# A change to a kernel

A Trainium2 kernel in raw Bass. Each change is traced through the code before it is run; then its result is given, and at the end why.

## The inputs

From the reference program:

~~~python
kernel_name = 'mk_seq_postln_d1_jaxref_r8_ce12b5'
_drawn_inputs = setup_inputs
def setup_inputs(seed: int=0):
    np.random.seed(seed)
    _w = jnp.asarray
    def _L0_attn_setup():
        import jax, jax.numpy as jnp
        import numpy as np
        LN_EPS = 1e-05
        DENOM_EPS = 1e-06
        NUM_HEADS = 16
        def _layer_norm(x, gamma, beta):
            mu = jnp.mean(x, axis=-1, keepdims=True)
            var = jnp.mean(jnp.square(x - mu), axis=-1, keepdims=True)
            return (x - mu) * jax.lax.rsqrt(var + LN_EPS) * gamma + beta
        key = jax.random.key(seed)
        k1, k2, k3 = jax.random.split(key, 3)
        B, L, D = (4, 512, 128)
        x = jax.random.normal(k1, (B, L, D), dtype=jnp.float32)
        gamma = jnp.ones((D,), dtype=jnp.float32)
        beta = jnp.zeros((D,), dtype=jnp.float32)
        Wqkv = jax.random.normal(k2, (D, 3 * D), dtype=jnp.float32) / np.sqrt(D)
        Wout = jax.random.normal(k3, (D, D), dtype=jnp.float32) / np.sqrt(D)
        return {'x': x, 'gamma': gamma, 'beta': beta, 'Wqkv': Wqkv, 'Wout': Wout}
    _L0_attn_in = _L0_attn_setup()
    def _L0_ffn_setup():
        import jax, jax.numpy as jnp
        import numpy as np
        B, S, D, E, F = (2, 256, 128, 14, 256)
        key = jax.random.key(seed)
        k = jax.random.split(key, 4)
        h = jax.random.normal(k[0], (B, S, D), dtype=jnp.float32)
        router_w = jax.random.normal(k[1], (D, E), dtype=jnp.float32) * 0.02
        w1 = jax.random.uniform(k[2], (E, D, F), dtype=jnp.float32, minval=-1.0, maxval=1.0) * float(np.sqrt(6.0 / D))
        w2 = jax.random.uniform(k[3], (E, F, D), dtype=jnp.float32, minval=-1.0, maxval=1.0) * float(np.sqrt(6.0 / F))
        b1 = jnp.zeros((E, F), dtype=jnp.float32)
        b2 = jnp.zeros((E, D), dtype=jnp.float32)
        return {'h': h, 'router_w': router_w, 'w1': w1, 'b1': b1, 'w2': w2, 'b2': b2}
    _L0_ffn_in = _L0_ffn_setup()
    _d = {'L0_attn_x': _L0_attn_in['x'], 'L0_attn_gamma': _L0_attn_in['gamma'], 'L0_attn_beta': _L0_attn_in['beta'], 'L0_attn_Wqkv': _L0_attn_in['Wqkv'], 'L0_attn_Wout': _L0_attn_in['Wout'], 'L0_ffn_router_w': _L0_ffn_in['router_w'], 'L0_ffn_w1': _L0_ffn_in['w1'], 'L0_ffn_b1': _L0_ffn_in['b1'], 'L0_ffn_w2': _L0_ffn_in['w2'], 'L0_ffn_b2': _L0_ffn_in['b2']}
    _x0 = _d['L0_attn_x']
    _d['L0_attn_x'] = jax.random.normal(jax.random.fold_in(jax.random.key(seed), 1), (2, 1024, 128), dtype=_x0.dtype)
    del _x0
    return _d
def setup_inputs(seed=0):
    import zlib
    import numpy as np
    out = dict(_drawn_inputs(seed))
    spreads = {'L0_attn_gamma': (1.0, 0.6),
     'L0_attn_beta': (0.0, 0.1),
     'L0_ffn_b1': (0.0, 0.784),
     'L0_ffn_b2': (0.0, 0.769)}
    factors = {}
    for name, (base, spread) in spreads.items():
        noise = np.random.default_rng([zlib.crc32(name.encode()), seed]).standard_normal(out[name].shape)
        drawn = base * np.exp(spread * noise) if base else spread * noise
        out[name] = jnp.asarray(drawn.astype(out[name].dtype))
    for name, factor in factors.items():
        out[name] = (out[name] * factor).astype(out[name].dtype)
    return out
~~~

## The kernel

This version passes the check below.

~~~python
from contextlib import ExitStack
import concourse.bass as bass
from concourse import mybir
F32 = mybir.dt.float32
BF16 = mybir.dt.bfloat16
F16 = mybir.dt.float16
I32 = mybir.dt.int32
ALU = mybir.AluOpType
ACT = mybir.ActivationFunctionType
AX = mybir.AxisListType.X
P = 128
D = 128
H, HD = 16, 8
E, F = 14, 256
B, S = 2, 1024
NT = B * S // P
C = 4
NC = NT // C
CB = NC // B
JB = S // P
FC = F // P
ROW = D + 1
WB = F + FC
LN_EPS = 1e-5
DENOM_EPS = 1e-6
U = 4
NP = NT + E - 1
TE = NT + 1
GROUPS = [(0, 4), (4, 8), (8, 12), (12, 14), (14, 15), (15, 16)]
KNOWN = "count() gives the number of experts that begin at or before a step, at most E - 1"
def done_after(j):
    return j - (E - 1) if 0 <= j - (E - 1) < NT else None
def group_of(t):
    return [start <= t < end for start, end in GROUPS].index(True)
def applied_at(j):
    first = [end - 1 + (E - 1) + 1 for start, end in GROUPS]
    return [t for t in range(NT) if first[group_of(t)] + (t - GROUPS[group_of(t)][0]) // 2 == j]
def build(nc, x, gamma, beta, wqkv, wout, router_w, w1, b1, w2, b2, out):
    with ExitStack() as ctx:
        def sb(name, shape, dt=F32):
            return ctx.enter_context(nc.sbuf_tensor(name, shape, dt))
        def ps(name, shape):
            return ctx.enter_context(nc.psum_tensor(name, shape, F32))
        def sem(name):
            return ctx.enter_context(nc.semaphore(name))
        x1_rows = nc.dram_tensor("x1_rows", [B * S, ROW], F32, kind="Internal").ap()
        out_rows = out.rearrange("b s d -> (b s) d")
        ident = sb("ident", [P, P])
        before = sb("before", [P, P], BF16)
        ones = sb("ones", [P, P], BF16)
        head_mask = sb("head_mask", [P, H])
        prio_i = sb("prio_i", [P, E], I32)
        prio = sb("prio", [P, E])
        step_i = sb("step_i", [P, E], I32)
        step_e = sb("step_e", [P, E])
        far = sb("far", [P, E])
        slot_i = sb("slot_i", [P, NT], I32)
        slot_no = sb("slot_no", [P, NT])
        col_i = sb("col_i", [P, P], I32)
        col_no = sb("col_no", [P, P], BF16)
        token_i = sb("token_i", [P, NT], I32)
        token_no = sb("token_no", [P, NT])
        wqkv_sb = sb("wqkv_sb", [P, 3 * D])
        wout_sb = sb("wout_sb", [P, D])
        rw_sb = sb("rw_sb", [P, E])
        vec_rows = sb("vec_rows", [E * FC + 2, P])
        vec_cols = sb("vec_cols", [P, E * FC + 2])
        w1_sb = sb("w1_sb", [P, E, WB])
        w2_sb = sb("w2_sb", [P, E, FC, D])
        b2_rows = sb("b2_rows", [E, D])
        b2_rest = sb("b2_rest", [E, 2, D])
        b2_part = sb("b2_part", [E, 3, D], BF16)
        b2_k = sb("b2_k", [P, E * D], BF16)
        x_sb = sb("x_sb", [P, NT, D])
        stats = sb("stats", [P, NT, 6])
        mv = sb("mv", [P, NT, 2])
        stats2 = sb("stats2", [P, NT, 6])
        mv2 = sb("mv2", [P, NT, 2])
        ve = sb("ve", [P, NT])
        ve2 = sb("ve2", [P, NT])
        rstd = sb("rstd", [P, NT])
        shift = sb("shift", [P, NT])
        rstd2 = sb("rstd2", [P, NT])
        exponent = sb("exponent", [P, C])
        xn = sb("xn", [P, NT, D])
        xn_t = sb("xn_t", [P, NT, P])
        q_exp = sb("q_exp", [P, NT * P])
        q_pos = sb("q_pos", [P, NT * P])
        q_t = sb("q_t", [P, NT, P])
        k_parts = sb("k_parts", [P, 2 * NT, D])
        k_exp, k_pos = k_parts[:, 0:NT, :], k_parts[:, NT:2 * NT, :]
        k_sb = sb("k_sb", [P, NT, D])
        v_sb = sb("v_sb", [P, NT, D + 1])
        kv_h = sb("kv_h", [P, B, D + H])
        den = sb("den", [P, C, H])
        rden = sb("rden", [P, C, H])
        att = sb("att", [P, NT, D])
        att_t = sb("att_t", [P, NT, P])
        pre = sb("pre", [P, NT, D])
        rows = sb("rows", [P, NT, ROW])
        x1_t = sb("x1_t", [P, NT, P])
        top = sb("top", [P, NT])
        is_top = sb("is_top", [P, C, E])
        ranked = sb("ranked", [P, C, E])
        first = sb("first", [P, NT])
        chosen = sb("chosen", [P, NT, E], BF16)
        lower = sb("lower", [P, NT, E], BF16)
        below = sb("below", [P, NT, E])
        e_exp = sb("e_exp", [P, NT, E])
        e_sum = sb("e_sum", [P, NT])
        place_m = sb("place_m", [P, NT, E])
        place_i = sb("place_i", [P, NT], I32)
        tile_i = sb("tile_i", [P, NT], I32)
        spot = sb("spot", [P, NT])
        in_tile = sb("in_tile", [P, NT, NT])
        ids = sb("ids", [P, NT, NT], F16)
        at_spot = sb("at_spot", [P, NT, P], BF16)
        source = sb("source", [P, NT], I32)
        begin_i = sb("begin_i", [P, E], I32)
        btile_i = sb("btile_i", [P, E], I32)
        begun = sb("begun", [P, E])
        count = sb("count", [P, 1])
        step_row = sb("step_row", [1, 32], I32)
        after_b = sb("after_b", [P, NT, E + 1])
        owner = sb("owner", [P, NT, E])
        share = sb("share", [P, NT, E])
        acc = sb("acc", [P, NT, ROW])
        xs_t = sb("xs_t", [P, NT, P])
        w1_cur = sb("w1_cur", [P, U, WB])
        hid = sb("hid", [P, U, FC, P])
        res = k_parts[:, 0:NT, :]
        st3 = sb("st3", [P, NT, 6])
        mv3 = sb("mv3", [P, NT, 2])
        ve3 = sb("ve3", [P, NT])
        rstd3 = sb("rstd3", [P, NT])
        ps_t = ps("ps_t", [P, C, P])
        ps_q = ps("ps_q", [P, C * P])
        ps_kv = ps("ps_kv", [P, C, 2 * D])
        ps_acc = ps("ps_acc", [P, 512])
        ps_num = ps("ps_num", [P, 2, 512])
        ps_o = ps("ps_o", [P, C, P])
        ps_kvh = ps_acc[:, 0:D + 1]
        ps_vec = ps_acc[:, 0:E * FC + 2]
        num_v = ps_num[:, :, 0:2 * (D + H)].rearrange("p b (i n) -> p b i n", i=2)
        def ps_lg(c):
            bank = ps_kv[:, 0, :] if c % 2 else ps_q
            return bank[:, 0:C * E].rearrange("p (i e) -> p i e", e=E)
        ps_rank = ps_acc[:, 0:TE * E].rearrange("p (t e) -> p t e", e=E)
        ps_src = ps_o[:, 0, 0:NT]
        ps_row = ps_t[0:1, 1, 0:32]
        ps_xt = [ps_t[:, 0, :], ps_q[:, 0:P]]
        ps_h = [ps_kv[:, 0, :].rearrange("p (c n) -> p c n", c=FC), ps_kv[:, 2, :].rearrange("p (c n) -> p c n", c=FC)]
        ps_y = [ps_num[:, 0, 0:D], ps_num[:, 1, 0:D]]
        x_in = [sem(f"x_in{c}") for c in range(NC)]
        vec_in, wqkv_in, wout_in, rw_in = sem("vec_in"), sem("wqkv_in"), sem("wout_in"), sem("rw_in")
        w1_in, w2_in, b2_in, b2k_in = sem("w1_in"), sem("w2_in"), sem("b2_in"), sem("b2k_in")
        pool_c = sem("pool_c")
        v_ones = sem("v_ones")
        vec_ps, vec_ok, b1_ok = sem("vec_ps"), sem("vec_ok"), sem("b1_ok")
        consts_ok = sem("consts_ok")
        b2_split, b2k_zero = sem("b2_split"), sem("b2k_zero")
        dve_s = sem("dve_s")
        ve_ok, rstd_ok = sem("ve_ok"), sem("rstd_ok")
        ve2_ok, rstd2_ok = sem("ve2_ok"), sem("rstd2_ok")
        ve3_ok, rstd3_ok = sem("ve3_ok"), sem("rstd3_ok")
        shift_ok = sem("shift_ok")
        xn_ok = sem("xn_ok")
        xt_ps, xt_ok = sem("xt_ps"), sem("xt_ok")
        q_ps, kv_ps = sem("q_ps"), sem("kv_ps")
        q_act, k_act, v_ok = sem("q_act"), sem("k_act"), sem("v_ok")
        q_ok, k_ok = sem("q_ok"), sem("k_ok")
        kvh_ps, kvh_ok = sem("kvh_ps"), sem("kvh_ok")
        num_ps, att_ok = sem("num_ps"), sem("att_ok")
        at_ps, at_ok = sem("at_ps"), sem("at_ok")
        wo_ps, pre_ok = sem("wo_ps"), sem("pre_ok")
        x1_ok, x1t_ps, x1t_ok = sem("x1_ok"), sem("x1t_ps"), sem("x1t_ok")
        lg_ps, chosen_ok, lower_ok = sem("lg_ps"), sem("chosen_ok"), sem("lower_ok")
        below_ok, eexp_ok = sem("below_ok"), sem("eexp_ok")
        weight_ok = sem("weight_ok")
        rk_ps, ids_ok, spot_ok = sem("rk_ps"), sem("ids_ok"), sem("spot_ok")
        src_ps, source_ok = sem("src_ps"), sem("source_ok")
        count_ok, row_ps, steps_ok = sem("count_ok"), sem("row_ps"), sem("steps_ok")
        x1_out = sem("x1_out")
        acc_in = [sem(f"acc_in{t}") for t in range(NT)]
        share_ok = sem("share_ok")
        px_ps, px_ok = sem("px_ps"), sem("px_ok")
        h_ps, hid_ok, y_ps, y_free = sem("h_ps"), sem("hid_ok"), sem("y_ps"), sem("y_free")
        y_ok, st3_ok, mv3_ok = sem("y_ok"), sem("st3_ok"), sem("mv3_ok")
        w1_cur_in = [sem(f"w1_cur_in{k}") for k in range(U)]
        out_in = sem("out_in")
        block = ctx.enter_context(nc.Block())
        N_CONSTS = 7
        (P_IDENT0, P_IDENT, P_BEF0, P_BEFORE, P_ONES, P_HM0, P_HM1, P_HEAD, P_PRIO, P_STEP, P_SLOT, P_COL,
         P_TOKENS, P_EXPONENT) = range(1, 15)
        def experts(engine):
            return nc.values_load_multi_w_load_instructions(step_row[0:1, 0:NP], engines=[engine.engine],
                                                            min_val=0, max_val=E - 1,
                                                            skip_runtime_bounds_check_because=KNOWN)[1]
        def tile_of(j, e):
            return nc.s_assert_within(j - e[j], max(0, j - (E - 1)), min(j, NT - 1),
                                      skip_runtime_bounds_check_because=KNOWN)
        @block.sync
        def _(sp):
            def load_x(c):
                b, h = c // CB, c % CB
                src = x[b].rearrange("(p j) d -> p j d", j=JB)[:, C * h:C * h + C, :]
                sp.dma_start(x_sb[:, C * c:C * c + C, :], src).then_inc(x_in[c], 16)
            load_x(0)
            load_x(1)
            load_x(2)
            load_x(3)
            sp.dma_start(wout_sb[:], wout).then_inc(wout_in, 16)
            sp.dma_start(rw_sb[:], router_w).then_inc(rw_in, 16)
            sp.dma_start(w1_sb[:, :, 0:F], w1.rearrange("e d f -> d e f")).then_inc(w1_in, 16)
            sp.dma_start(w2_sb[:], w2.rearrange("e (c f) d -> f e c d", f=P)).then_inc(w2_in, 16)
            sp.wait_ge(b2_split, 1)
            sp.wait_ge(b2k_zero, 1)
            for i in range(3):
                sp.dma_start(b2_k[i:i + 1, :], b2_part[:, i, :]).then_inc(b2k_in, 16)
            def store_x1(c):
                b, h = c // CB, c % CB
                sp.wait_ge(x1_ok, c + 1)
                sp.wait_ge(weight_ok, c + 1)
                dst = x1_rows.rearrange("(b p j) d -> b p j d", b=B, j=JB)[b][:, C * h:C * h + C, :]
                sp.dma_start(dst, rows[:, C * c:C * c + C, :]).then_inc(x1_out, 16)
            def load_w1(j):
                if j >= U:
                    sp.wait_ge(hid_ok, 2 * (j - U) + 2)
                sp.dma_start(w1_cur[:, j % U, :],
                             w1_sb[:, bass.ds(e[j], 1), :].rearrange("p a n -> p (a n)")).then_inc(w1_cur_in[j % U], 16)
            for c in range(NC):
                store_x1(c)
            sp.wait_ge(w1_in, 16)
            sp.wait_ge(b1_ok, 1)
            sp.wait_ge(steps_ok, 1)
            e = experts(sp)
            for j in range(NP):
                load_w1(j)
            sp.wait_ge(out_in, 16 * NT)
        @block.gpsimd
        def _(pool):
            pool.memset(ident[:], 0.0).then_inc(pool_c, 1)
            pool.wait_ge(pool_c, P_IDENT0)
            pool.affine_select(out=ident[:], in_=ident[:], compare_op=ALU.not_equal, fill=1.0, base=0,
                               pattern=[[-1, P]], channel_multiplier=1).then_inc(pool_c, 1)
            pool.memset(before[:], 1.0).then_inc(pool_c, 1)
            pool.wait_ge(pool_c, P_BEF0)
            pool.affine_select(out=before[:], in_=before[:], compare_op=ALU.is_gt, fill=0.0, base=0,
                               pattern=[[1, P]], channel_multiplier=-1).then_inc(pool_c, 1)
            pool.memset(ones[:], 1.0).then_inc(pool_c, 1)
            pool.memset(head_mask[:], 1.0).then_inc(pool_c, 1)
            pool.wait_ge(pool_c, P_HM0)
            pool.affine_select(out=head_mask[:], in_=head_mask[:], compare_op=ALU.is_ge, fill=0.0, base=0,
                               pattern=[[-HD, H]], channel_multiplier=1).then_inc(pool_c, 1)
            pool.wait_ge(pool_c, P_HM1)
            pool.affine_select(out=head_mask[:], in_=head_mask[:], compare_op=ALU.is_ge, fill=0.0, base=HD - 1,
                               pattern=[[HD, H]], channel_multiplier=-1).then_inc(pool_c, 1)
            pool.iota(prio_i[:], pattern=[[-1, E]], base=E, channel_multiplier=0).then_inc(pool_c, 1)
            pool.iota(step_i[:], pattern=[[-1, E]], base=0, channel_multiplier=1).then_inc(pool_c, 1)
            pool.iota(slot_i[:], pattern=[[P, NT]], base=0, channel_multiplier=1).then_inc(pool_c, 1)
            pool.iota(col_i[:], pattern=[[1, P]], base=0, channel_multiplier=0).then_inc(pool_c, 1)
            for b in range(B):
                t = pool.iota(token_i[:, b * JB:(b + 1) * JB], pattern=[[1, JB]], base=b * S, channel_multiplier=JB)
            t.then_inc(pool_c, 1)
            pool.memset(v_sb[:, :, D:D + 1], 1.0).then_inc(v_ones, 1)
            pool.memset(exponent[:], -0.5).then_inc(pool_c, 1)
            def power(out_, in_, done):
                pool.tensor_tensor(out_, in_, exponent[:, 0:in_.shape[1]], ALU.pow).then_inc(done, 1)
            def rstd_1(c):
                pool.wait_ge(ve_ok, c + 1)
                power(rstd[:, C * c:C * c + C], ve[:, C * c:C * c + C], rstd_ok)
            def rstd_2(c):
                pool.wait_ge(ve2_ok, c + 1)
                power(rstd2[:, C * c:C * c + C], ve2[:, C * c:C * c + C], rstd2_ok)
            def norm1(c):
                pool.wait_ge(x_in[c], 16)
                pool.wait_ge(shift_ok, c)
                for t in range(C * c, C * c + C):
                    pool.tensor_scalar(xn[:, t, :], x_sb[:, t, :], rstd[:, t:t + 1], shift[:, t:t + 1],
                                       ALU.mult, ALU.add).then_inc(xn_ok, 1)
            pool.wait_ge(pool_c, P_EXPONENT)
            rstd_1(0)
            rstd_1(1)
            norm1(1)
            rstd_1(2)
            norm1(2)
            rstd_1(3)
            norm1(3)
            rstd_2(0)
            rstd_2(1)
            rstd_2(2)
            rstd_2(3)
            last_token = pool.to_reg(B * S - 1)
            pool.wait_ge(x1_out, 16 * NC)
            pool.wait_ge(source_ok, 1)
            for t in range(NT):
                pool.indirect_dma_start(acc[:, t, :], None, x1_rows,
                                        bass.IndirectOffsetOnAxis(ap=source[:, t:t + 1], axis=0),
                                        bounds_check=last_token, oob_is_err=False).then_inc(acc_in[t], 16)
            stored = 0
            for j in range(NP + 3):
                for g, (start, end) in enumerate(GROUPS):
                    if done_after(j) == end - 1:
                        pool.wait_ge(ve3_ok, g + 1)
                        power(rstd3[:, start:end], ve3[:, start:end], rstd3_ok)
                for t in applied_at(j):
                    stored += 1
                    pool.wait_ge(y_ok, stored)
                    pool.indirect_dma_start(out_rows, bass.IndirectOffsetOnAxis(ap=source[:, t:t + 1], axis=0),
                                            res[:, t, :], None, bounds_check=last_token,
                                            oob_is_err=False).then_inc(out_in, 16)
        @block.scalar
        def _(act):
            act.dma_start(vec_rows[0:E * FC, :], b1.rearrange("e (c f) -> (e c) f", c=FC)).then_inc(vec_in, 16)
            act.dma_start(vec_rows[E * FC:E * FC + 1, :], gamma.rearrange("(a d) -> a d", a=1)).then_inc(vec_in, 16)
            act.dma_start(vec_rows[E * FC + 1:E * FC + 2, :], beta.rearrange("(a d) -> a d", a=1)).then_inc(vec_in, 16)
            act.dma_start(wqkv_sb[:], wqkv).then_inc(wqkv_in, 16)
            act.dma_start(b2_rows[:], b2).then_inc(b2_in, 16)
            def xt(c):
                act.wait_ge(xt_ps, c + 1)
                act.activation(xn_t[:, C * c:C * c + C, :], ps_t[:], ACT.Identity, bias=vec_cols[:, E * FC + 1:E * FC + 2],
                               scale=vec_cols[:, E * FC:E * FC + 1]).then_inc(xt_ok, 1)
            def q(c):
                act.wait_ge(q_ps, c + 1)
                act.activation(q_exp[:, c * C * P:(c + 1) * C * P], ps_q[:], ACT.Exp).then_inc(q_act, 1)
                act.activation(q_pos[:, c * C * P:(c + 1) * C * P], ps_q[:], ACT.Relu).then_inc(q_act, 1)
            def kv(c):
                act.wait_ge(kv_ps, c + 1)
                act.activation(k_exp[:, C * c:C * c + C, :], ps_kv[:, :, 0:D], ACT.Exp).then_inc(k_act, 1)
                act.activation(k_pos[:, C * c:C * c + C, :], ps_kv[:, :, 0:D], ACT.Relu).then_inc(k_act, 1)
                act.copy(v_sb[:, C * c:C * c + C, 0:D], ps_kv[:, :, D:2 * D]).then_inc(v_ok, 1)
            def at(c):
                act.wait_ge(at_ps, c + 1)
                act.copy(att_t[:, C * c:C * c + C, :], ps_o[:]).then_inc(at_ok, 1)
            def x1t(c):
                act.wait_ge(x1t_ps, c + 1)
                act.copy(x1_t[:, C * c:C * c + C, :], ps_t[:]).then_inc(x1t_ok, 1)
            def eexp(c):
                act.wait_ge(below_ok, c + 1)
                act.activation(e_exp[:, C * c:C * c + C, :], below[:, C * c:C * c + C, :], ACT.Exp).then_inc(eexp_ok, 1)
            act.preload_act_table(ACT.Exp)
            act.wait_ge(vec_ok, 1)
            xt(0)
            xt(1)
            q(0)
            kv(0)
            xt(2)
            q(1)
            kv(1)
            xt(3)
            q(2)
            at(0)
            kv(2)
            at(1)
            q(3)
            kv(3)
            x1t(0)
            x1t(1)
            eexp(0)
            at(2)
            eexp(1)
            at(3)
            x1t(2)
            x1t(3)
            eexp(2)
            eexp(3)
            def tile_t(t):
                act.wait_ge(px_ps, t + 1)
                act.copy(xs_t[:, t, :], ps_xt[t % 2]).then_inc(px_ok, 1)
            def gelu(j, k):
                act.wait_ge(h_ps, j + 1)
                for c in range(FC):
                    act.activation(hid[:, k, c, :], ps_h[j % 2][:, c, :], ACT.Gelu,
                                   bias=w1_cur[:, k, F + c:F + c + 1]).then_inc(hid_ok, 1)
            act.preload_act_table(ACT.Gelu)
            tile_t(0)
            tile_t(1)
            gelu(0, 0)
            for j in range(NP - 1):
                if j + 2 < NT:
                    tile_t(j + 2)
                gelu(j + 1, (j + 1) % U)
        @block.vector
        def _(dve):
            links = [0]
            def link(ins):
                links[0] += 1
                ins.then_inc(dve_s, 1)
                dve.wait_ge(dve_s, links[0])
            def step(ins):
                links[0] += 1
                ins.then_inc(dve_s, 1)
                return links[0]
            def after(n):
                dve.wait_ge(dve_s, n)
            dve.wait_ge(pool_c, P_TOKENS)
            dve.tensor_copy(prio[:], prio_i[:]).then_inc(consts_ok, 1)
            dve.tensor_copy(slot_no[:], slot_i[:]).then_inc(consts_ok, 1)
            dve.tensor_copy(col_no[:], col_i[:]).then_inc(consts_ok, 1)
            dve.tensor_copy(token_no[:], token_i[:]).then_inc(consts_ok, 1)
            dve.tensor_scalar(far[:], step_i[:], float(NT - 1), float(4 * NT), ALU.is_ge,
                              ALU.mult).then_inc(consts_ok, 1)
            dve.memset(after_b[:, :, E:E + 1], 0.0).then_inc(consts_ok, 1)
            dve.wait_ge(consts_ok, N_CONSTS - 1)
            dve.tensor_tensor(step_e[:], far[:], step_i[:], ALU.add).then_inc(consts_ok, 1)
            def stats1(c):
                dve.wait_ge(x_in[c], 16)
                ts = range(C * c, C * c + C)
                for t in ts:
                    last = dve.bn_stats(stats[:, t, :], x_sb[:, t, :])
                link(last)
                for t in ts:
                    last = dve.bn_aggr(mv[:, t, :], stats[:, t, :])
                link(last)
                dve.tensor_scalar(ve[:, C * c:C * c + C], mv[:, C * c:C * c + C, 1], LN_EPS, None,
                                  ALU.add).then_inc(ve_ok, 1)
            def shift1(c):
                o = slice(C * c, C * c + C)
                dve.wait_ge(rstd_ok, c + 1)
                dve.scalar_tensor_tensor(out=shift[:, o], in0=mv[:, o, 0], scalar=-1.0, in1=rstd[:, o],
                                         op0=ALU.mult, op1=ALU.mult).then_inc(shift_ok, 1)
            stats1(0)
            stats1(1)
            dve.wait_ge(rstd_ok, 1)
            for t in range(C):
                dve.tensor_scalar(xn[:, t, :], x_sb[:, t, :], mv[:, t, 0:1], rstd[:, t:t + 1],
                                  ALU.subtract, ALU.mult).then_inc(xn_ok, 1)
            shift1(1)
            dve.wait_ge(vec_ps, 1)
            dve.tensor_copy(vec_cols[:], ps_vec).then_inc(vec_ok, 1)
            stats1(2)
            dve.wait_ge(b2_in, 16)
            link(dve.tensor_copy(b2_part[:, 0, :], b2_rows[:]))
            link(dve.tensor_tensor(b2_rest[:, 0, :], b2_rows[:], b2_part[:, 0, :], ALU.subtract))
            link(dve.tensor_copy(b2_part[:, 1, :], b2_rest[:, 0, :]))
            link(dve.tensor_tensor(b2_rest[:, 1, :], b2_rest[:, 0, :], b2_part[:, 1, :], ALU.subtract))
            dve.tensor_copy(b2_part[:, 2, :], b2_rest[:, 1, :]).then_inc(b2_split, 1)
            dve.memset(b2_k[:].bitcast(I32), 0).then_inc(b2k_zero, 1)
            def elu_q(c):
                o = slice(c * C * P, (c + 1) * C * P)
                dve.wait_ge(q_act, 2 * c + 2)
                dve.scalar_tensor_tensor(out=q_t[:, C * c:C * c + C, :].rearrange("p i n -> p (i n)"), in0=q_exp[:, o],
                                         scalar=1.0, in1=q_pos[:, o], op0=ALU.min, op1=ALU.add).then_inc(q_ok, 1)
            def elu_k(c):
                o = slice(C * c, C * c + C)
                dve.wait_ge(k_act, 2 * c + 2)
                dve.scalar_tensor_tensor(out=k_sb[:, o, :], in0=k_exp[:, o, :], scalar=1.0, in1=k_pos[:, o, :],
                                         op0=ALU.min, op1=ALU.add).then_inc(k_ok, 1)
            def heads(b):
                dve.wait_ge(kvh_ps, b + 1)
                dve.wait_ge(pool_c, P_HEAD)
                dve.tensor_tensor(kv_h[:, b, 0:D].rearrange("p (h e) -> p h e", e=HD),
                                  ps_kvh[:, 0:D].rearrange("p (h e) -> p h e", e=HD),
                                  head_mask[:].unsqueeze(2).to_broadcast([P, H, HD]), ALU.mult).then_inc(kvh_ok, 1)
                dve.tensor_scalar(kv_h[:, b, D:D + H], head_mask[:], ps_kvh[:, D:D + 1], None,
                                  ALU.mult).then_inc(kvh_ok, 1)
            def divide(c):
                dve.wait_ge(num_ps, c + 1)
                link(dve.tensor_scalar(den[:].rearrange("p (b i) h -> p b i h", b=2), num_v[:, :, :, D:D + H],
                                       DENOM_EPS, None, ALU.add))
                link(dve.reciprocal(rden[:], den[:]))
                for b in range(2):
                    t = C * c + 2 * b
                    dve.tensor_tensor(att[:, t:t + 2, :].rearrange("p i (h e) -> p i h e", e=HD),
                                      num_v[:, b, :, 0:D].rearrange("p i (h e) -> p i h e", e=HD),
                                      rden[:, 2 * b:2 * b + 2, :].unsqueeze(3).to_broadcast([P, 2, H, HD]),
                                      ALU.mult).then_inc(att_ok, 1)
            def stats2_(c):
                ts = range(C * c, C * c + C)
                dve.wait_ge(wo_ps, c + 1)
                dve.scalar_tensor_tensor(out=pre[:, C * c:C * c + C, :], in0=x_sb[:, C * c:C * c + C, :], scalar=2.0,
                                         in1=ps_o[:], op0=ALU.mult, op1=ALU.add).then_inc(pre_ok, 1)
                dve.wait_ge(pre_ok, c + 1)
                for t in ts:
                    last = dve.bn_stats(stats2[:, t, :], pre[:, t, :])
                link(last)
                for t in ts:
                    last = dve.bn_aggr(mv2[:, t, :], stats2[:, t, :])
                link(last)
                dve.tensor_scalar(ve2[:, C * c:C * c + C], mv2[:, C * c:C * c + C, 1], LN_EPS, None,
                                  ALU.add).then_inc(ve2_ok, 1)
            def x1(c):
                dve.wait_ge(rstd2_ok, c + 1)
                for t in range(C * c, C * c + C):
                    last = dve.tensor_scalar(rows[:, t, 0:D], pre[:, t, :], mv2[:, t, 0:1], rstd2[:, t:t + 1],
                                             ALU.subtract, ALU.mult)
                last.then_inc(x1_ok, 1)
            def route(c):
                o = slice(C * c, C * c + C)
                lg = ps_lg(c)
                prio_b = prio[:].unsqueeze(1).to_broadcast([P, C, E])
                top_b = top[:, o].unsqueeze(2).to_broadcast([P, C, E])
                dve.wait_ge(lg_ps, c + 1)
                link(dve.tensor_reduce(top[:, o], lg, AX, ALU.max))
                link(dve.tensor_tensor(is_top[:], lg, top_b, ALU.is_equal))
                link(dve.tensor_tensor(ranked[:], is_top[:], prio_b, ALU.mult))
                link(dve.tensor_reduce(first[:, o], ranked[:], AX, ALU.max))
                first_b = first[:, o].unsqueeze(2).to_broadcast([P, C, E])
                dve.tensor_tensor(lower[:, o, :], first_b, prio_b, ALU.is_gt).then_inc(lower_ok, 1)
                dve.tensor_tensor(chosen[:, o, :], prio_b, first_b, ALU.is_equal).then_inc(chosen_ok, 1)
                dve.tensor_tensor(below[:, o, :], lg, top_b, ALU.subtract).then_inc(below_ok, 1)
            def weigh(c):
                o = slice(C * c, C * c + C)
                dve.wait_ge(eexp_ok, c + 1)
                link(dve.tensor_reduce(e_sum[:, o], e_exp[:, o, :], AX, ALU.add))
                dve.reciprocal(rows[:, o, D], e_sum[:, o]).then_inc(weight_ok, 1)
            def place():
                dve.wait_ge(rk_ps, NC)
                link(dve.tensor_tensor(place_m[:], ps_rank[:, 0:NT, :], chosen[:], ALU.mult))
                with nc.allow_low_precision(reason="places are whole numbers below 2**24"):
                    link(dve.tensor_reduce(place_i[:], place_m[:], AX, ALU.add))
                link(dve.tensor_scalar(tile_i[:], place_i[:], 7, None, ALU.logical_shift_right))
                dve.scalar_tensor_tensor(out=spot[:], in0=tile_i[:], scalar=float(-P), in1=place_i[:],
                                         op0=ALU.mult, op1=ALU.add)
                link(dve.tensor_tensor(in_tile[:], col_i[:, 0:NT].unsqueeze(1).to_broadcast([P, NT, NT]),
                                       tile_i[:].unsqueeze(2).to_broadcast([P, NT, NT]), ALU.is_equal))
                dve.tensor_tensor(ids[:], in_tile[:], token_no[:].unsqueeze(2).to_broadcast([P, NT, NT]),
                                  ALU.mult).then_inc(ids_ok, 1)
                for t in range(NT):
                    dve.tensor_scalar(at_spot[:, t, :], col_no[:], spot[:, t:t + 1], None,
                                      ALU.is_equal).then_inc(spot_ok, 1)
            def steps():
                link(dve.tensor_copy(begin_i[:], ps_rank[:, NT, :]))
                link(dve.tensor_scalar(btile_i[:], begin_i[:], 7, None, ALU.logical_shift_right))
                link(dve.tensor_tensor(begun[:, 1:E], btile_i[:, 1:E], step_e[:, 1:E], ALU.is_le))
                dve.tensor_reduce(count[:], begun[:, 1:E], AX, ALU.add).then_inc(count_ok, 1)
            def sources():
                dve.wait_ge(src_ps, 1)
                dve.tensor_copy(source[:], ps_src).then_inc(source_ok, 1)
            def owned():
                link(dve.tensor_tensor(after_b[:, :, 0:E], begin_i[:].unsqueeze(1).to_broadcast([P, NT, E]),
                                       slot_no[:].unsqueeze(2).to_broadcast([P, NT, E]), ALU.is_le))
                link(dve.tensor_tensor(owner[:], after_b[:, :, 0:E], after_b[:, :, 1:E + 1], ALU.subtract))
            shift1(2)
            stats1(3)
            elu_q(0)
            shift1(3)
            elu_k(0)
            elu_q(1)
            elu_k(1)
            dve.wait_ge(consts_ok, N_CONSTS)
            heads(0)
            divide(0)
            elu_q(2)
            divide(1)
            stats2_(0)
            elu_k(2)
            elu_q(3)
            x1(0)
            stats2_(1)
            elu_k(3)
            x1(1)
            route(0)
            heads(1)
            weigh(0)
            divide(2)
            route(1)
            divide(3)
            stats2_(2)
            weigh(1)
            stats2_(3)
            x1(2)
            dve.wait_ge(w1_in, 16)
            dve.tensor_copy(w1_sb[:, :, F:WB],
                            vec_cols[:, 0:E * FC].rearrange("p (e c) -> p e c", c=FC)).then_inc(b1_ok, 1)
            x1(3)
            route(2)
            weigh(2)
            route(3)
            weigh(3)
            place()
            steps()
            sources()
            dve.wait_ge(row_ps, 1)
            dve.tensor_copy(step_row[:], ps_row).then_inc(steps_ok, 1)
            owned()
            dve.wait_ge(steps_ok, 1)
            e = experts(dve)
            def weighted(t):
                dve.wait_ge(acc_in[t], 16)
                dve.tensor_scalar(share[:, t, :], owner[:, t, :], acc[:, t, D:D + 1], None,
                                  ALU.mult).then_inc(share_ok, 1)
            def add(j):
                tile = acc[:, bass.ds(tile_of(j, e), 1), 0:D].rearrange("p a d -> p (a d)")
                dve.wait_ge(share_ok, min(j, NT - 1) + 1)
                dve.wait_ge(y_ps, j + 1)
                if j:
                    dve.wait_ge(y_free, j)
                dve.scalar_tensor_tensor(out=tile, in0=ps_y[j % 2],
                                         scalar=share[:].rearrange("p t e -> p (t e)")[:, bass.ds(tile_of(j, e) * E + e[j], 1)],
                                         in1=tile, op0=ALU.mult, op1=ALU.add).then_inc(y_free, 1)
            def apply(t):
                dve.wait_ge(rstd3_ok, group_of(t) + 1)
                dve.tensor_scalar(res[:, t, :], acc[:, t, 0:D], mv3[:, t, 0:1], rstd3[:, t:t + 1],
                                  ALU.subtract, ALU.mult).then_inc(y_ok, 1)
            for j in range(NP + 3):
                if j < NT:
                    weighted(j)
                if j < NP:
                    add(j)
                t = done_after(j)
                if t is not None:
                    dve.wait_ge(y_free, j + 1)
                    dve.bn_stats(st3[:, t, :], acc[:, t, 0:D]).then_inc(st3_ok, 1)
                for a in applied_at(j):
                    apply(a)
                if t is not None:
                    dve.wait_ge(st3_ok, t + 1)
                    dve.bn_aggr(mv3[:, t, :], st3[:, t, :]).then_inc(mv3_ok, 1)
                for start, end in GROUPS:
                    if t == end - 1:
                        dve.wait_ge(mv3_ok, end)
                        dve.tensor_scalar(ve3[:, start:end], mv3[:, start:end, 1], LN_EPS, None,
                                          ALU.add).then_inc(ve3_ok, 1)
        @block.tensor
        def _(pe):
            def mm(o, l, r, start=True, stop=True):
                return pe.matmul(o, l, r, start=start, stop=stop)
            def tr_x(c):
                pe.wait_ge(xn_ok, C * c + C)
                if c:
                    pe.wait_ge(xt_ok, c)
                for i in range(C):
                    last = pe.transpose(ps_t[:, i, :], xn[:, C * c + i, :], ident[:])
                last.then_inc(xt_ps, 1)
            def proj_q(c):
                pe.wait_ge(xt_ok, c + 1)
                if c:
                    pe.wait_ge(q_act, 2 * c)
                mm(ps_q[:], wqkv_sb[:, 0:D], xn_t[:, C * c:C * c + C, :].rearrange("p i n -> p (i n)")).then_inc(q_ps, 1)
            def proj_kv(c):
                if c:
                    pe.wait_ge(v_ok, c)
                    pe.wait_ge(k_act, 2 * c)
                for i in range(C):
                    last = mm(ps_kv[:, i, :], xn_t[:, C * c + i, :], wqkv_sb[:, D:3 * D])
                last.then_inc(kv_ps, 1)
            def sum_kv(c):
                if c == CB:
                    pe.wait_ge(kvh_ok, 2)
                pe.wait_ge(k_ok, c + 1)
                pe.wait_ge(v_ok, c + 1)
                for t in range(C * c, C * c + C):
                    last = mm(ps_kvh, k_sb[:, t, :], v_sb[:, t, :], t % JB == 0, t % JB == JB - 1)
                if c % CB == CB - 1:
                    last.then_inc(kvh_ps, 1)
            def num(c):
                pe.wait_ge(kvh_ok, 2 * (c // CB) + 2)
                pe.wait_ge(q_ok, c + 1)
                if c:
                    pe.wait_ge(att_ok, 2 * c)
                for i in range(C):
                    last = mm(num_v[:, i // 2, i % 2, :], q_t[:, C * c + i, :], kv_h[:, c // CB, :])
                last.then_inc(num_ps, 1)
            def tr_att(c):
                pe.wait_ge(att_ok, 2 * c + 2)
                if c:
                    pe.wait_ge(pre_ok, c)
                for i in range(C):
                    last = pe.transpose(ps_o[:, i, :], att[:, C * c + i, :], ident[:])
                last.then_inc(at_ps, 1)
            def proj_out(c):
                pe.wait_ge(at_ok, c + 1)
                for i in range(C):
                    last = mm(ps_o[:, i, :], att_t[:, C * c + i, :], wout_sb[:])
                last.then_inc(wo_ps, 1)
            def tr_x1(c):
                pe.wait_ge(x1_ok, c + 1)
                pe.wait_ge(xt_ok, NC)
                if c:
                    pe.wait_ge(x1t_ok, c)
                for i in range(C):
                    last = pe.transpose(ps_t[:, i, :], rows[:, C * c + i, 0:D], ident[:])
                last.then_inc(x1t_ps, 1)
            def logits(c):
                pe.wait_ge(x1t_ok, c + 1)
                if c == 0:
                    pe.wait_ge(q_act, 2 * NC)
                elif c == 1:
                    pe.wait_ge(k_act, 2 * NC)
                    pe.wait_ge(v_ok, NC)
                else:
                    pe.wait_ge(below_ok, c - 1)
                for i in range(C):
                    last = mm(ps_lg(c)[:, i, :], x1_t[:, C * c + i, :], rw_sb[:])
                last.then_inc(lg_ps, 1)
            def ranks(c):
                pe.wait_ge(lower_ok, c + 1)
                pe.wait_ge(chosen_ok, c + 1)
                if c == 0:
                    pe.wait_ge(kvh_ok, 2 * B)
                for t in range(C * c, C * c + C):
                    mm(ps_rank, ones[:], lower[:, t:t + 1, :].to_broadcast([P, TE, E]), t == 0, False)
                    if t + 1 < NT:
                        mm(ps_rank[:, t + 1:NT, :], ones[:], chosen[:, t:t + 1, :].to_broadcast([P, NT - 1 - t, E]),
                           False, False)
                mm(ps_rank[:, C * c:C * c + C, :], before[:], chosen[:, C * c:C * c + C, :],
                   False, c == NC - 1).then_inc(rk_ps, 1)
            def invert():
                pe.wait_ge(ids_ok, 1)
                pe.wait_ge(pre_ok, NC)
                for t in range(NT):
                    pe.wait_ge(spot_ok, t + 1)
                    last = mm(ps_src, at_spot[:, t, :], ids[:, t, :], t == 0, t == NT - 1)
                last.then_inc(src_ps, 1)
            pe.wait_ge(pool_c, P_IDENT)
            pe.wait_ge(vec_in, 48)
            pe.transpose(ps_vec, vec_rows[:], ident[0:E * FC + 2, 0:E * FC + 2]).then_inc(vec_ps, 1)
            tr_x(0)
            tr_x(1)
            pe.wait_ge(wqkv_in, 16)
            proj_q(0)
            proj_kv(0)
            tr_x(2)
            proj_q(1)
            proj_kv(1)
            pe.wait_ge(v_ones, 1)
            pe.wait_ge(vec_ok, 1)
            sum_kv(0)
            tr_x(3)
            proj_q(2)
            sum_kv(1)
            num(0)
            proj_kv(2)
            tr_att(0)
            num(1)
            pe.wait_ge(wout_in, 16)
            proj_out(0)
            proj_q(3)
            tr_att(1)
            proj_kv(3)
            proj_out(1)
            sum_kv(2)
            tr_x1(0)
            pe.wait_ge(rw_in, 16)
            logits(0)
            tr_x1(1)
            sum_kv(3)
            num(2)
            pe.wait_ge(pool_c, P_ONES)
            pe.wait_ge(consts_ok, N_CONSTS)
            ranks(0)
            logits(1)
            tr_att(2)
            num(3)
            proj_out(2)
            ranks(1)
            tr_att(3)
            proj_out(3)
            tr_x1(2)
            logits(2)
            tr_x1(3)
            ranks(2)
            logits(3)
            ranks(3)
            invert()
            pe.wait_ge(count_ok, 1)
            pe.wait_ge(x1t_ok, NC)
            mm(ps_row, count[:], ident[:, 0:32]).then_inc(row_ps, 1)
            def turn(t):
                pe.wait_ge(acc_in[t], 16)
                if t >= 2:
                    pe.wait_ge(px_ok, t - 1)
                pe.transpose(ps_xt[t % 2], acc[:, t, 0:D], ident[:]).then_inc(px_ps, 1)
            def hidden(j):
                pe.wait_ge(px_ok, min(j, NT - 1) + 1)
                pe.wait_ge(w1_cur_in[j % U], 16 * (j // U) + 16)
                tile = xs_t[:, bass.ds(tile_of(j, e), 1), :].rearrange("p a n -> p (a n)")
                for c in range(FC):
                    last = mm(ps_h[j % 2][:, c, :], w1_cur[:, j % U, c * P:(c + 1) * P], tile)
                last.then_inc(h_ps, 1)
            def output(j):
                pe.wait_ge(hid_ok, 2 * j + 2)
                if j >= 2:
                    pe.wait_ge(y_free, j - 1)
                for c in range(FC):
                    mm(ps_y[j % 2], hid[:, j % U, c, :], w2_sb[:, bass.ds(e[j], 1), c, :].rearrange("p a n -> p (a n)"),
                       c == 0, False)
                mm(ps_y[j % 2], ones[:], b2_k[:, bass.ds(e[j] * D, D)], False, True).then_inc(y_ps, 1)
            pe.wait_ge(steps_ok, 1)
            e = experts(pe)
            pe.wait_ge(w2_in, 16)
            pe.wait_ge(b2k_in, 48)
            turn(0)
            turn(1)
            hidden(0)
            for j in range(NP):
                if j + 1 < NP:
                    hidden(j + 1)
                if j + 2 < NT:
                    turn(j + 2)
                output(j)
INPUTS = ["L0_attn_x", "L0_attn_gamma", "L0_attn_beta", "L0_attn_Wqkv", "L0_attn_Wout", "L0_ffn_router_w",
          "L0_ffn_w1", "L0_ffn_b1", "L0_ffn_w2", "L0_ffn_b2"]
def kernel(**inputs):
    import numpy as np
    import concourse.bacc as bacc
    from concourse.bass_utils import run_bass_kernel_spmd
    nc = bacc.Bacc("TRN2", target_bir_lowering=False, num_devices=1)
    arrays, args = {}, []
    for name in INPUTS:
        arrays[name] = np.ascontiguousarray(inputs[name])
        args.append(nc.dram_tensor(name, arrays[name].shape, F32, kind="ExternalInput").ap())
    out = nc.dram_tensor("out", arrays["L0_attn_x"].shape, F32, kind="ExternalOutput").ap()
    build(nc, *args, out)
    result = run_bass_kernel_spmd(nc, [arrays], core_ids=[0])
    return result.results[0]["out"]
~~~

## The check

Each version is built for the chip and then run in the instruction-level simulator with its race detector on. The run must end, and the outputs must be finite and agree with the reference within bounds. A version can fail by a data race, a semaphore race, a deadlock, NaN or inf, wrong values, a read of memory that it has not written, or a refusal by the build. The simulator fills memory that was never written with NaN and refuses most reads of bytes that still belong to an earlier tile.

## Change 1, to the kernel above

~~~diff
--- before.py
+++ after.py
@@ -48,6 +48,7 @@
         ident = sb("ident", [P, P])
         before = sb("before", [P, P], BF16)
         ones = sb("ones", [P, P], BF16)
+        nothing = sb("nothing", [P, TE * E], BF16)
         head_mask = sb("head_mask", [P, H])
         prio_i = sb("prio_i", [P, E], I32)
         prio = sb("prio", [P, E])
@@ -145,6 +146,7 @@
         def ps_lg(c):
             bank = ps_kv[:, 0, :] if c % 2 else ps_q
             return bank[:, 0:C * E].rearrange("p (i e) -> p i e", e=E)
+        ps_idle = ps_num[:, 0, 0:224]
         ps_rank = ps_acc[:, 0:TE * E].rearrange("p (t e) -> p t e", e=E)
         ps_src = ps_o[:, 0, 0:NT]
         ps_row = ps_t[0:1, 1, 0:32]
@@ -155,7 +157,7 @@
         vec_in, wqkv_in, wout_in, rw_in = sem("vec_in"), sem("wqkv_in"), sem("wout_in"), sem("rw_in")
         w1_in, w2_in, b2_in, b2k_in = sem("w1_in"), sem("w2_in"), sem("b2_in"), sem("b2k_in")
         pool_c = sem("pool_c")
-        v_ones = sem("v_ones")
+        v_ones, nothing_ok = sem("v_ones"), sem("nothing_ok")
         vec_ps, vec_ok, b1_ok = sem("vec_ps"), sem("vec_ok"), sem("b1_ok")
         consts_ok = sem("consts_ok")
         b2_split, b2k_zero = sem("b2_split"), sem("b2k_zero")
@@ -263,6 +265,7 @@
                 t = pool.iota(token_i[:, b * JB:(b + 1) * JB], pattern=[[1, JB]], base=b * S, channel_multiplier=JB)
             t.then_inc(pool_c, 1)
             pool.memset(v_sb[:, :, D:D + 1], 1.0).then_inc(v_ones, 1)
+            pool.memset(nothing[:], 0.0).then_inc(nothing_ok, 1)
             pool.memset(exponent[:], -0.5).then_inc(pool_c, 1)
             def power(out_, in_, done):
                 pool.tensor_tensor(out_, in_, exponent[:, 0:in_.shape[1]], ALU.pow).then_inc(done, 1)
@@ -616,6 +619,12 @@
         def _(pe):
             def mm(o, l, r, start=True, stop=True):
                 return pe.matmul(o, l, r, start=start, stop=stop)
+            def add_nothing(n):
+                for i in range(n):
+                    mm(ps_rank, ones[:], nothing[:].rearrange("p (t e) -> p t e", e=E), False, False)
+            def keep_busy(n):
+                for i in range(n):
+                    mm(ps_idle, ones[:], nothing[:, 0:224])
             def tr_x(c):
                 pe.wait_ge(xn_ok, C * c + C)
                 if c:
@@ -740,20 +749,30 @@
             pe.wait_ge(pool_c, P_ONES)
             pe.wait_ge(consts_ok, N_CONSTS)
             ranks(0)
+            pe.wait_ge(b2k_zero, 1)
             logits(1)
             tr_att(2)
             num(3)
             proj_out(2)
             ranks(1)
+            add_nothing(2)
             tr_att(3)
+            add_nothing(5)
             proj_out(3)
+            add_nothing(24)
             tr_x1(2)
+            add_nothing(5)
             logits(2)
             tr_x1(3)
+            add_nothing(4)
             ranks(2)
             logits(3)
+            add_nothing(10)
             ranks(3)
+            pe.wait_ge(att_ok, 2 * NC)
+            keep_busy(14)
             invert()
+            keep_busy(4)
             pe.wait_ge(count_ok, 1)
             pe.wait_ge(x1t_ok, NC)
             mm(ps_row, count[:], ident[:, 0:32]).then_inc(row_ps, 1)
@@ -781,7 +800,9 @@
             e = experts(pe)
             pe.wait_ge(w2_in, 16)
             pe.wait_ge(b2k_in, 48)
+            keep_busy(24)
             turn(0)
+            keep_busy(6)
             turn(1)
             hidden(0)
             for j in range(NP):
~~~

### Trace

1. Hunks in order.
 - New SBUF tile `nothing`, [P, TE*E] BF16 with TE*E = 17*14 = 238, so 476 bytes per partition.
 - New view `ps_idle = ps_num[:, 0, 0:224]`: first 2 KiB bank of `ps_num`, 896 bytes.
 - New semaphore `nothing_ok`.
 - Pool: a memset of `nothing` to 0.0, incrementing `nothing_ok`, placed between the `v_ones` memset and the `exponent` memset.
 - PE helpers: `add_nothing` (into `ps_rank`, start and stop False) and `keep_busy` (into `ps_idle`, start and stop True).
 - PE main stream: `pe.wait_ge(b2k_zero, 1)` after `ranks(0)`; `add_nothing` counts 2, 5, 24, 5, 4, 10; `pe.wait_ge(att_ok, 2 * NC)`; `keep_busy(14)`, then `keep_busy(4)` after `invert()`.
 - PE expert stage: `keep_busy(24)` before `turn(0)`, `keep_busy(6)` before `turn(1)`.

2. Legality and shapes. `nothing[:].rearrange("p (t e) -> p t e", e=E)` gives [128, 17, 14], equal to `ps_rank`. `ones` is [128, 128] BF16, so the output covers 128 partitions. 238 and 224 columns both stay below 512 fp32, one bank. Both operands are BF16 in SBUF and the output is fp32 PSUM. The pool memset targets SBUF, which GpSimd may write. The tile adds 476 bytes; the large tiles together come to roughly 200,000 bytes against about 212,992 usable, which leaves more than 5 KiB. One semaphore is added to roughly a hundred. Nothing is refused here.

3. Who orders the writing of `nothing` before the PE reads it? `nothing_ok` is incremented and no printed line waits on it. The PE waits on `b2k_zero`, which is raised by a different engine for a different tile:
 `dve.memset(b2_k[:].bitcast(I32), 0).then_inc(b2k_zero, 1)`.
 Question: can the PE pass that wait while `nothing` is still unwritten?

4. The chain behind `b2k_zero`, traced backwards. On DVE the memset comes after `dve.wait_ge(rstd_ok, 1)` and after `shift1(1)`, which waits for `rstd_ok` at 2. `rstd_ok` is raised only by `power(rstd...)` on pool, and that runs after `pool.wait_ge(pool_c, P_EXPONENT)`, value 14. The `nothing` memset does not touch `pool_c`, so the numbering stays intact: P_TOKENS is 13, and the `exponent` memset brings it to 14. The `nothing` memset stands before the `exponent` memset in the pool stream.

5. Does completion of the `exponent` memset imply completion of the `nothing` memset? The Trainium skill's GPSIMD page warns that consecutive Pool instructions are no barrier between the cores. It also says that each core begins N+1 only when it has finished its share of N, and that an instruction completes only when all eight cores report their writes drained. So count 14 requires all eight cores to have finished `exponent`, and each of them finished its share of `nothing` first. The chain is: `nothing` written, `pool_c` 14, pool wait, `rstd_ok`, DVE wait, `b2k_zero`, PE wait. The read is ordered, although through a borrowed semaphore.

6. Is every read of `nothing` after that PE wait? The wait sits after `ranks(0)`. The first use is `add_nothing(2)` after `ranks(1)`, and all others come later in the PE stream. `nothing` is written once, so no later writer exists. `ones` is covered by the earlier `pe.wait_ge(pool_c, P_ONES)`.

7. Can the borrowed wait hang? DVE reaches the `b2_k` memset before `elu_q(0)`, needing `b2_in` (a DMA with no wait) and `rstd_ok` at 2, `vec_ps`, and `x_in` for the early chunks. None of these depends on PE work after `ranks(0)`. SP also waits for `b2k_zero` at 1; a wait does not consume the count. One increment, two waiters.

8. Accumulation in `ps_rank`. `ranks(0)` at t = 0 issues `mm(ps_rank, ..., t == 0, False)` over all 238 columns, opening the group. `add_nothing` then adds 128 products of 1 × 0 per element, exactly 0, with `start` False, so set bits mean addition and the sums stay unchanged. The last `add_nothing(10)` precedes `ranks(3)`, whose final matmul has stop true at c = 3. Totals: 2+5+24+5+4+10 = 50 matmuls, all inside the open group and none after it closes.

9. Bank of `ps_acc` during those 50. DVE readers of that bank: `vec_cols` copy (early), `heads(0)`, `heads(1)`, and later `place()` and `steps()`. `ranks(0)` waits `kvh_ok` at 2*B = 4, which follows both reads by `heads(1)`. `place()` waits `rk_ps` at NC = 4, raised by the last matmul of `ranks(3)`. PE matmuls complete in program order, so every added write precedes that increment. No reader overlaps. The intervening transposes, projections and `num(3)` write `ps_o`, `ps_t`, `ps_q`, `ps_kv`, `ps_num`, other banks, so no other `first_mm` clears this group's bits.

10. `keep_busy` in bank 0 of `ps_num`. Prior readers are `divide(c)`: the `den` read is linked, and each of the two `att` writes increments `att_ok`, giving 2 per c and 8 after `divide(3)`. `pe.wait_ge(att_ok, 2 * NC)` asks for 8, so the last read from either bank has finished. `num(3)` was issued long before, so the wait can be met: `divide(3)` precedes `place()` and needs only `num_ps` at 4.

11. Later users of that bank are `ps_y[0] = ps_num[:, 0, 0:D]`. Its first write is `output(0)`, after `keep_busy(6)`, with start true on c = 0. DVE reads it after `y_ps` at 1, whose matmul follows every `keep_busy` in program order. No `keep_busy` runs inside the j loop. `add(1)` and later are untouched. Stale zeros in columns 128 to 223 are read by nobody.

12. Neighbours. `keep_busy(14)` sits between `ranks(3)` and `invert()`, whose group lies in `ps_o`; `keep_busy(4)` comes after that group ends. `keep_busy(24)` and `(6)` surround `turn(0)`, which writes `ps_t`. `count` and `ps_row` are unaffected. No semaphore count is altered on the PE side, since the added matmuls carry no increment.

13. Weighing. The riskiest new access is the PE read of `nothing` without a wait on `nothing_ok`. It is closed by `pool.wait_ge(pool_c, P_EXPONENT)` followed by the `rstd_ok` wait on DVE ahead of `b2k_zero`. The remaining doubt is whether the detector credits that transitive order. The forecast is a pass with unchanged values.

Verdict before the run: it passes the check (chance of passing: 92 in 100).

### Result

The version passed the check. It also gave the right result on a Trainium2 chip.

## Why change 1 passed

A near version failed with a data race:

~~~text
RaceCondition: Single-core race (core 0)
READ(b2_k) without proper synchronization with prior op WRITE(b2_k) that updates b2k_in to 16, but this READ only waited on b2k_in >= 0. The prior op is SDMA packets on HWDGE queue of SP (qSPDynamicHW) engines 0,1,2,3,4,5,6,7,8,9,10,11,12,13 (#8 on engine 0).
Prior Instruction I-62 :  SP DMACopy wait:S[b2k_zero]>=1 out=[dt.bfloat16@b2_k_set:[[1792, 1], [128, 14], [1, 128]]] in=[dt.bfloat16@b2_part_set:[[384, 14], [1, 1], [1, 128]]] queue=qSPDynamicHW mode=Copy oob_is_err=True cce_op=AluOpType.bypass single_packet=False ant_dge_precooked=False  update:S[b2k_in]+=16
[cut]
~~~

From that version to this one:

~~~diff
--- before.py
+++ after.py
@@ -49,4 +49,5 @@
         before = sb("before", [P, P], BF16)
         ones = sb("ones", [P, P], BF16)
+        nothing = sb("nothing", [P, TE * E], BF16)
         head_mask = sb("head_mask", [P, H])
         prio_i = sb("prio_i", [P, E], I32)
@@ -157,5 +158,5 @@
         w1_in, w2_in, b2_in, b2k_in = sem("w1_in"), sem("w2_in"), sem("b2_in"), sem("b2k_in")
         pool_c = sem("pool_c")
-        v_ones = sem("v_ones")
+        v_ones, nothing_ok = sem("v_ones"), sem("nothing_ok")
         vec_ps, vec_ok, b1_ok = sem("vec_ps"), sem("vec_ok"), sem("b1_ok")
         consts_ok = sem("consts_ok")
@@ -265,4 +266,5 @@
             t.then_inc(pool_c, 1)
             pool.memset(v_sb[:, :, D:D + 1], 1.0).then_inc(v_ones, 1)
+            pool.memset(nothing[:], 0.0).then_inc(nothing_ok, 1)
             pool.memset(exponent[:], -0.5).then_inc(pool_c, 1)
             def power(out_, in_, done):
@@ -620,8 +622,8 @@
             def add_nothing(n):
                 for i in range(n):
-                    mm(ps_rank, ones[:], b2_k[:, 0:TE * E].rearrange("p (t e) -> p t e", e=E), False, False)
+                    mm(ps_rank, ones[:], nothing[:].rearrange("p (t e) -> p t e", e=E), False, False)
             def keep_busy(n):
                 for i in range(n):
-                    mm(ps_idle, ones[:], b2_k[:, 0:224])
+                    mm(ps_idle, ones[:], nothing[:, 0:224])
             def tr_x(c):
                 pe.wait_ge(xn_ok, C * c + C)
~~~

The most exposed access is the PE read of `nothing`: its memset raises `nothing_ok`, on which nothing waits. The order comes through other lines. Pool issues the `nothing` memset before the `exponent` memset, then runs `pool.wait_ge(pool_c, P_EXPONENT)` before any `power(rstd...)`. DVE waits for `rstd_ok` at 1 and 2 before the memset that raises `b2k_zero`, and the PE waits for `b2k_zero` after `ranks(0)`, ahead of the first `add_nothing(2)`. By the skill's GPSIMD page a core starts its next instruction only after its own share, and completion needs all eight cores.

In the near version the zero operand was `b2_k[:, 0:TE * E]`. `b2k_zero` covers only the DVE memset; SP waits for the same semaphore and then writes three rows of `b2_k` by DMA. The message names that pair: a READ of `b2_k` that "only waited on b2k_in >= 0", against I-62. `pe.wait_ge(b2k_in, 48)` comes only before the expert stage. Here `nothing` has one writer, so no DMA can meet the read. Had the bias rows landed first, nonzero values would have been added into `ps_rank`; that is not run. The deciding rule, from the message and the DMA page, is that a read of bytes that an earlier DMA writes must be ordered after the DMA's completion, for example by a wait for its completion semaphore, directly or through other engines.

The trace in hindsight. The forecast was right. Steps 3 to 6 decided it: they noticed that `nothing_ok` has no waiter and followed the order through `pool_c` at 14, `rstd_ok`, DVE and `b2k_zero`. Step 8 adds 2+5+24+5+4+10 = 50 zero matmuls inside the open group, and step 10 needs `att_ok` at 8, both correct. The detector raised no race.

To carry over. When filler matmuls borrow a tile as a zero operand, list every later writer of that tile, DMAs included, and check that the semaphore waited on covers the last writer before the read and that any writer meant to come after the read is ordered after it; for a new tile whose own semaphore has no waiter, follow the order through other engines to the read.
